# A change to a kernel

A Trainium2 kernel in raw Bass. Each change is traced through the code before it is run; then its result is given, and at the end why.

## The inputs

From the reference program:

~~~python
kernel_name = 'mk_conv_seq_d1_conv_nchw256_r2_398f8d'
_drawn_inputs = setup_inputs
def setup_inputs(seed: int=0):
    np.random.seed(seed)
    _w = jnp.asarray
    def _rec_inputs():
        import jax
        import jax.numpy as jnp
        _gk = jax.random.key(seed)
        x = -0.0002928 + 1 * jax.random.normal(jax.random.fold_in(_gk, 1), (4, 128, 32, 32), jnp.float32)
        return x
    x = _rec_inputs()
    def _L0_conv_setup():
        import jax, jax.numpy as jnp
        import numpy as np
        EPS = 1e-05
        N_GROUPS = 4
        key = jax.random.key(seed)
        ks = jax.random.split(key, 4)
        B, C, H, W = (4, 128, 32, 32)
        x = jax.random.normal(ks[0], (B, C, H, W), dtype=jnp.float32)
        gn_gamma = jnp.ones((C,), dtype=jnp.float32)
        gn_beta = jnp.zeros((C,), dtype=jnp.float32)
        w_qkv = jax.random.normal(ks[1], (3 * C, C), dtype=jnp.float32) / np.sqrt(C)
        b_qkv = jnp.zeros((3 * C,), dtype=jnp.float32)
        w_out = jax.random.normal(ks[2], (C, C), dtype=jnp.float32) / np.sqrt(C)
        b_out = jnp.zeros((C,), dtype=jnp.float32)
        return {'x': x, 'gn_gamma': gn_gamma, 'gn_beta': gn_beta, 'w_qkv': w_qkv, 'b_qkv': b_qkv, 'w_out': w_out, 'b_out': b_out}
    _L0_conv_all = _L0_conv_setup()
    _L0_conv_in = {k: v for k, v in _L0_conv_all.items() if k in ('gn_gamma', 'gn_beta', 'w_qkv', 'b_qkv', 'w_out', 'b_out')}
    del _L0_conv_all
    return {'x': x, 'L0_conv_gn_gamma': _L0_conv_in['gn_gamma'], 'L0_conv_gn_beta': _L0_conv_in['gn_beta'], 'L0_conv_w_qkv': _L0_conv_in['w_qkv'], 'L0_conv_b_qkv': _L0_conv_in['b_qkv'], 'L0_conv_w_out': _L0_conv_in['w_out'], 'L0_conv_b_out': _L0_conv_in['b_out']}
def setup_inputs(seed=0):
    import zlib
    import numpy as np
    out = dict(_drawn_inputs(seed))
    spreads = {'L0_conv_gn_gamma': (1.0, 0.2),
     'L0_conv_gn_beta': (0.0, 0.1),
     'L0_conv_b_qkv': (0.0, 0.1),
     'L0_conv_b_out': (0.0, 0.1)}
    factors = {}
    for name, (base, spread) in spreads.items():
        noise = np.random.default_rng([zlib.crc32(name.encode()), seed]).standard_normal(out[name].shape)
        drawn = base * np.exp(spread * noise) if base else spread * noise
        out[name] = jnp.asarray(drawn.astype(out[name].dtype))
    for name, factor in factors.items():
        out[name] = (out[name] * factor).astype(out[name].dtype)
    return out
~~~

## The kernel

This version passes the check below. Lines that stand in the diff are not repeated here, as marked.

~~~python
import concourse.bass as bass
from concourse import mybir
from contextlib import ExitStack
def attention_kernel(nc, x, vectors, weights, out):
    fp32 = mybir.dt.float32
    fp32r = mybir.dt.float32r
    ALU = mybir.AluOpType
    ACT = mybir.ActivationFunctionType
    AX = mybir.AxisListType
    BATCHES, C, H, W = x.shape
    N = H * W
    GROUPS = 4
    CG = C // GROUPS
    EPS = 1e-5
    SCALE = float(C) ** -0.5
    HALF = 512
    HALVES = N // HALF
    BLOCKS = N // 128
    QB = HALF // 128
# ... lines 20 to 26 stand in the diff
    ctx = ExitStack()
    with ctx:
        def sb(name, shape, dt=fp32):
            return ctx.enter_context(nc.sbuf_tensor(name, shape, dt))
        def ps(name, shape):
            return ctx.enter_context(nc.psum_tensor(name, shape, fp32))
        def sem(name):
            return ctx.enter_context(nc.semaphore(name))
        xs = sb("xs", [C, BATCHES * N])
        vecs = sb("vecs", [C, 6])
        GAMMA, BETA, BQ, BK, BV, BOUT = (vecs[:, i:i + 1] for i in range(6))
        ws = sb("ws", [128, 4, C])
# ... lines 39 to 45 stand in the diff
        bq_scaled = sb("bq_scaled", [C, 1])
# ... lines 47 to 58 stand in the diff
        y_keys = sb("y_keys", [C, N])
        q_hi, q_lo = sb("q_hi", [C, N], fp32r), sb("q_lo", [C, N], fp32r)
        k_hi, k_lo = sb("k_hi", [C, 2 * N], fp32r), sb("k_lo", [C, 2 * N], fp32r)
        v_hi, v_lo = sb("v_hi", [128, N], fp32r), sb("v_lo", [128, N], fp32r)
        neg_max = sb("neg_max", [128, BLOCKS])
        row_sum = sb("row_sum", [128, BLOCKS])
        inv_sum = sb("inv_sum", [128, BLOCKS])
        probs = sb("probs", [128, RING, N])
        pt_hi = sb("pt_hi", [128, 2, BLOCKS, HALF], fp32r)
        pt_lo = sb("pt_lo", [128, 2, BLOCKS, HALF], fp32r)
        result = sb("result", [C, 2, HALF])
        scores = ps("scores", [128, 2, N])
        turned = ps("turned", [128, 2, HALF])
# ... lines 72 to 77 stand in the diff
        s_vecs = sem("vectors_loaded")
        s_const = sem("constants_made")
        s_step = sem("dve_step")
        s_means = sem("channel_means_ready")
        s_gmean = sem("group_means_ready")
        s_spread = sem("channel_spreads_ready")
        s_gvar = sem("group_variances_ready")
        s_var_eps = sem("variance_eps_ready")
        s_rstd = sem("rstd_ready")
        s_norm = sem("norm_ready")
        s_w_hi = sem("weight_heads_ready")
        s_w_lo = sem("weight_tails_ready")
# ... lines 90 to 98 stand in the diff
        s_pj = sem("projected_ready")
        s_pj_hi = sem("projection_head_ready")
        s_pj_lo = sem("projection_tail_ready")
        s_scores = sem("scores_ready")
        s_max = sem("max_ready")
        s_exp = sem("exp_ready")
        s_inv = sem("inv_sum_ready")
        s_probs = sem("probs_normalised")
        s_turned = sem("probs_turned")
        s_pt_hi = sem("turned_head_ready")
        s_pt_lo = sem("turned_tail_ready")
        s_mixed = sem("mixed_chunk_done")
        s_result = sem("result_ready")
        s_stored = [sem("stored_even"), sem("stored_odd")]
        s_pool = sem("pool_go")
        block_ctx = ctx.enter_context(nc.Block())
        def wait(eng, s, value):
            if isinstance(value, int) and value <= 0:
                return
            eng.wait_ge(s, value)
        @block_ctx.sync
        def _(sp):
            sp.dma_start(xs[:, 0:HALF], x_v[0, :, 0:HALF]).then_inc(s_x[0], 16)
            sp.dma_start(ws[:, :, :], weights.rearrange("p (t c) -> p t c", t=4)).then_inc(s_w, 16)
            for b in range(1, BATCHES):
                sp.dma_start(xs[:, b * N:(b + 1) * N], x_v[b]).then_inc(s_x[b], 16)
            def store(b, g):
                sp.wait_ge(s_result, PAIR_GROUPS * b + g + 1)
                sp.dma_start(out_v[b, :, g * HALF:(g + 1) * HALF] if isinstance(b, int) else
                             out_v[bass.ds(b, 1), :, g * HALF:(g + 1) * HALF].rearrange("b c n -> (b c) n"),
                             result[:, g, :]).then_inc(s_stored[g], 16)
            with sp.Fori(0, BATCHES) as b:
                for g in range(PAIR_GROUPS):
                    store(b, g)
            for g in range(PAIR_GROUPS):
                sp.wait_ge(s_stored[g], 16 * BATCHES)
        @block_ctx.gpsimd
        def _(pool):
            pool.memset(ident[:, :], 0.0).then_inc(s_const, 1)
            pool.memset(group_mean[:, :], 0.0).then_inc(s_const, 1)
            pool.memset(minus_half[:, :], -0.5).then_inc(s_const, 1)
            pool.wait_ge(s_const, 3)
            pool.affine_select(out=ident[:, :], in_=ident[:, :], compare_op=ALU.not_equal, fill=1.0,
                               base=0, pattern=[[-1, 128]], channel_multiplier=1).then_inc(s_const, 1)
# ... lines 143 to 153 stand in the diff
            def normalise(b, i):
                pool.wait_ge(s_inv, BLOCKS * b + i + 1)
                pool.sem_inc(s_pool, 1)
# ... lines 157 to 174 stand in the diff
                steps(b + 1, 0, QB)
            steps(BATCHES - 1, QB, BLOCKS, last=True)
        @block_ctx.scalar
        def _(act):
            act.dma_start(xs[:, HALF:N], x_v[0, :, HALF:N]).then_inc(s_x_half, 16)
            act.dma_start(vecs[:, :], vectors).then_inc(s_vecs, 16)
            def y_head(c):
                act.wait_ge(s_y, c)
                act.wait_ge(s_pj, PJ * c - PJ + Q1 + 1)
# ... lines 184 to 190 stand in the diff
                    act.wait_ge(s_pj, PJ * c)
                act.activation(y_keys[:, :], y[:, :], ACT.Copy).then_inc(s_y_keys, 1)
            def projection_head(c, p, bank=projected):
# ... lines 194 to 203 stand in the diff
                    half = bass.ds((p - VA) * HALF, HALF)
                    act.activation(v_hi[:, half], bank, ACT.Copy).then_inc(s_pj_hi, 1)
            def exponentials(b, i):
                act.wait_ge(s_max, BLOCKS * b + i + 1)
                wait(act, s_turned, 2 * (BLOCKS * b + i - RING + 1))
                act.activation(probs[:, i % RING, :], scores[:, i % 2, :], ACT.Exp,
                               bias=neg_max[:, i:i + 1], accum_out=row_sum[:, i:i + 1]).then_inc(s_exp, 1)
            def turned_heads(b, i):
                g = i // QB
                if i % QB == 0:
                    wait(act, s_mixed, QB * (PAIR_GROUPS * b + g - 1))
                for j in range(2):
                    act.wait_ge(s_turned, 2 * (BLOCKS * b + i) + j + 1)
                    act.activation(pt_hi[:, g, j * KB:(j + 1) * KB, i % QB * 128:(i % QB + 1) * 128],
                                   turned[:, j, :].rearrange("p (k n) -> p k n", k=KB),
                                   ACT.Copy).then_inc(s_pt_hi, 1)
            act.wait_ge(s_w, 16)
            act.activation(wq_hi[:, :], WQ_T, ACT.Copy, scale=SCALE).then_inc(s_w_hi, 1)
            act.activation(wk_hi[:, :], WK_T, ACT.Copy).then_inc(s_w_hi, 1)
            act.wait_ge(s_norm, 1)
# ... lines 224 to 232 stand in the diff
            keep_y(0)
            def steps(b, lo, hi, last=False, first=False):
                for i in range(lo, hi):
# ... lines 236 to 242 stand in the diff
                    if i in (4, 7) and not last:
                        projection_head(b + 1, {4: K0, 7: Q1}[i])
                    if i + 2 < BLOCKS:
# ... lines 246 to 253 stand in the diff
            with act.Fori(0, BATCHES - 1) as b:
                steps(b, QB, BLOCKS)
                steps(b + 1, 0, QB)
            steps(BATCHES - 1, QB, BLOCKS, last=True)
        @block_ctx.vector
        def _(dve):
            steps_done = [0]
            def step(ins):
                steps_done[0] += 1
                ins.then_inc(s_step, 1)
            def own_steps():
                dve.wait_ge(s_step, steps_done[0])
            def half_stats(b, h):
                if b > 0:
                    dve.wait_ge(s_x[b], 16)
                else:
                    dve.wait_ge((s_x[0], s_x_half)[h], 16)
                step(dve.bn_stats(stats[:, b * HALVES + h, :],
                                  xs[:, b * N + h * HALF:b * N + (h + 1) * HALF]))
            def channel_stats(lo, hi):
                own_steps()
                for b in range(lo, hi):
                    mm = dve.bn_aggr(mean_var[:, b, :], stats[:, b * HALVES:(b + 1) * HALVES, :]
                                     .rearrange("p a k -> p (a k)"))
# ... lines 278 to 307 stand in the diff
            def projection_tail(c, p, bank=projected):
# ... lines 309 to 320 stand in the diff
                else:
                    half = bass.ds((p - VA) * HALF, HALF)
                    dve.tensor_tensor(v_lo[:, half], bank, v_hi[:, half].bitcast(fp32),
                                      ALU.subtract).then_inc(s_pj_lo, 1)
            def maximum(b, i):
                dve.wait_ge(s_scores, BLOCKS * b + i + 1)
                dve.tensor_reduce(neg_max[:, i:i + 1], scores[:, i % 2, :], AX.X, ALU.max,
                                  negate=True).then_inc(s_max, 1)
            def inverse_sum(b, i):
                dve.wait_ge(s_exp, BLOCKS * b + i + 1)
                dve.reciprocal(inv_sum[:, i:i + 1], row_sum[:, i:i + 1]).then_inc(s_inv, 1)
            def turned_tails(b, i):
                g = i // QB
                for j in range(2):
                    dve.wait_ge(s_pt_hi, 2 * (BLOCKS * b + i) + j + 1)
                    at = (slice(None), g, slice(j * KB, (j + 1) * KB), slice(i % QB * 128, (i % QB + 1) * 128))
                    dve.tensor_tensor(pt_lo[at], turned[:, j, :].rearrange("p (k n) -> p k n", k=KB),
                                      pt_hi[at].bitcast(fp32), ALU.subtract).then_inc(s_pt_lo, 1)
            def results(b, g, bank=mixed):
                group = PAIR_GROUPS * b + g
                dve.wait_ge(s_mixed, QB * (group + 1))
                if not isinstance(b, int) or b >= 1:
                    dve.wait_ge(s_stored[g], 16 * b)
                dve.scalar_tensor_tensor(out=result[:, g, :], in0=bank[:, :], scalar=out_bias[:, :],
                                         in1=xs[:, bass.ds(b * N + g * HALF, HALF)], op0=ALU.add,
                                         op1=ALU.add).then_inc(s_result, 1)
            half_stats(0, 0)
            half_stats(0, 1)
            channel_stats(0, 1)
            channel_spreads(0, 1, 1, projected)
            dve.wait_ge(s_w_hi, 1)
            dve.scalar_tensor_tensor(out=wq_lo[:, :], in0=WQ_T, scalar=SCALE,
                                     in1=wq_hi[:, :].bitcast(fp32), op0=ALU.mult,
                                     op1=ALU.subtract).then_inc(s_w_lo, 1)
            variances(0, 1, 1, projected)
            dve.wait_ge(s_w_hi, 2)
# ... lines 357 to 391 stand in the diff
                    ahead = (b, i + 2) if i + 2 < BLOCKS else (b + 1, i + 2 - BLOCKS)
# ... lines 393 to 404 stand in the diff
                        projection_tail(b, VA)
                    if i == 4 and not last:
                        projection_tail(b + 1, K0)
                    if i + 2 < BLOCKS or not last:
                        inverse_sum(*ahead)
                    if i == 7:
                        results(b, 0)
                    if i == 7 and not last:
# ... lines 413 to 423 stand in the diff
            steps(0, 0, QB, first=True)
            with dve.Fori(0, BATCHES - 1) as b:
                steps(b, QB, BLOCKS)
                steps(b + 1, 0, QB)
            steps(BATCHES - 1, QB, BLOCKS, last=True)
            results(BATCHES - 1, 1, projected)
        @block_ctx.tensor
# ... lines 431 to 441 stand in the diff
                pe.matmul(to, w_hi, m_lo, start=False, stop=False)
                return pe.matmul(to, w_lo, m_hi, start=False, stop=True)
            def projection(c, p, bank=projected):
                if bank is projected:
                    wait(pe, s_pj_lo, PJ * c + p)
# ... lines 447 to 453 stand in the diff
                else:
                    if p == VA:
                        pe.wait_ge(s_y_keys, c + 1)
                    for j in range(KB):
                        key = ((p - VA) * KB + j) * 128
                        mm = pe.matmul(projected[:, j * 128:(j + 1) * 128], y_keys[:, key:key + 128],
                                       wv_out[:, :], start=True, stop=True)
# ... lines 461 to 467 stand in the diff
                query = slice(i * 128, (i + 1) * 128)
                keys = [bass.ds(b % 2 * N + h * HALF, HALF) for h in range(HALVES)]
                to = [scores[:, i % 2, h * HALF:(h + 1) * HALF] for h in range(HALVES)]
                for h in range(HALVES):
                    pe.matmul(to[h], q_hi[:, query], k_hi[:, keys[h]], start=True, stop=False)
                    pe.matmul(to[h], q_hi[:, query], k_lo[:, keys[h]], start=False, stop=False)
                for h in range(HALVES):
                    mm = pe.matmul(to[h], q_lo[:, query], k_hi[:, keys[h]], start=False, stop=True)
                mm.then_inc(s_scores, 1)
            def turn(b, i):
                pe.wait_ge(s_probs, BLOCKS * b + i + 1)
                for j in range(2):
                    wait(pe, s_pt_lo, 2 * (BLOCKS * b + i - 1) + j + 1)
                    for k in range(KB):
                        key = (j * KB + k) * 128
                        mm = pe.transpose(turned[:, j, k * 128:(k + 1) * 128],
                                          probs[:, i % RING, key:key + 128], ident[:, :])
                    mm.then_inc(s_turned, 1)
            def mix(b, g, chunk, bank=mixed):
                group = PAIR_GROUPS * b + g
                if chunk == 0 and bank is mixed:
                    wait(pe, s_result, group)
                if chunk % 2 == 0:
                    pe.wait_ge(s_pt_lo, 2 * (QB * group + QB - 1) + chunk // 2 + 1)
                    if g == 0:
                        pe.wait_ge(s_pj_lo, PJ * b + (VA, VB)[chunk // 2] + 1)
                for k in range(PAIR * chunk, PAIR * (chunk + 1)):
                    channels = slice(k * 128, (k + 1) * 128)
                    pe.matmul(bank[:, :], v_hi[:, channels], pt_hi[:, g, k, :], start=(k == 0), stop=False)
                    pe.matmul(bank[:, :], v_hi[:, channels], pt_lo[:, g, k, :], start=False, stop=False)
# ... lines 498 to 506 stand in the diff
            pe.matmul(scores[:, 1, C:C + 1], WOUT_T, BV, start=True, stop=True).then_inc(s_wv, 1)
            for _ in range(WARM):
# ... lines 509 to 520 stand in the diff
                for i in range(lo, hi):
# ... lines 522 to 537 stand in the diff
                        projection(b + 1, {4: K0, 7: Q1}[i])
                    if i >= QB:
                        mix(b, 0, i - QB)
                    elif not first:
                        mix(b - 1, 1, i)
                    if i == 6 and ahead:
                        block_scores(*scored)
                    if i == 3:
                        projection(b, VB)
            steps(0, 0, QB, first=True)
            with pe.Fori(0, BATCHES - 1) as b:
                steps(b, QB, BLOCKS)
                steps(b + 1, 0, QB)
            steps(BATCHES - 1, QB, BLOCKS, last=True)
            for chunk in range(QB):
                mix(BATCHES - 1, 1, chunk, projected)
WARM = 12
PAIR_GROUPS = 2
_N = 'L0_conv_'
def kernel(**inputs):
    import numpy as _np
    import concourse.bacc as _bacc
    from concourse import mybir as _mybir
    from concourse.bass_utils import run_bass_kernel_spmd as _run
    x = _np.ascontiguousarray(inputs['x'])
    c = x.shape[1]
    wq, wk, wv = _np.asarray(inputs[_N + 'w_qkv']).reshape(3, c, c)
    bq, bk, bv = _np.asarray(inputs[_N + 'b_qkv']).reshape(3, c)
    vectors = _np.ascontiguousarray(_np.stack(
        [inputs[_N + 'gn_gamma'], inputs[_N + 'gn_beta'], bq, bk, bv, inputs[_N + 'b_out']], axis=1))
    weights = _np.ascontiguousarray(_np.concatenate(
        [wq.T, wk.T, wv, _np.asarray(inputs[_N + 'w_out']).T], axis=1))
    nc = _bacc.Bacc("TRN2", target_bir_lowering=False, num_devices=1)
    arrays, args = {}, []
    for name, a in (("x", x), ("vectors", vectors), ("weights", weights)):
        arrays[f"in_{name}_dram"] = a
        args.append(nc.dram_tensor(f"in_{name}_dram", a.shape, _mybir.dt.from_np(a.dtype), kind="ExternalInput").ap())
    args.append(nc.dram_tensor("out_0_dram", x.shape, _mybir.dt.float32, kind="ExternalOutput").ap())
    attention_kernel(nc, *args)
    r = _run(nc, [arrays], core_ids=[0])
    return r.results[0]["out_0_dram"]
~~~

## The check

Each version is built for the chip and then run in the instruction-level simulator with its race detector on. The run must end, and the outputs must be finite and agree with the reference within bounds. A version can fail by a data race, a semaphore race, a deadlock, NaN or inf, wrong values, a read of memory that it has not written, or a refusal by the build. The simulator fills memory that was never written with NaN and refuses most reads of bytes that still belong to an earlier tile.

## Change 1, to the kernel above

~~~diff
--- before.py
+++ after.py
@@ -20,7 +20,7 @@
     KB = HALF // 128
     PAIR = BLOCKS // QB
     PJ = 6
-    K0, K1, Q0, Q1, VA, VB = range(PJ)
+    K0, Q0, K1, Q1, VA, VB = range(PJ)
     RING = 4
     x_v = x.rearrange("b c h w -> b c (h w)")
     out_v = out.rearrange("b c h w -> b c (h w)")
@@ -39,7 +39,9 @@
         WQ_T, WK_T, WV, WOUT_T = (ws[:, i, :] for i in range(4))
         ident = sb("ident", [128, 128])
         group_mean = sb("group_mean", [128, 128])
+        minus_mean = sb("minus_mean", [128, 128])
         minus_half = sb("minus_half", [128, BATCHES])
+        centring = sb("centring", [128, 128])
         wq_hi, wq_lo = sb("wq_hi", [C, C], fp32r), sb("wq_lo", [C, C], fp32r)
         wk_hi, wk_lo = sb("wk_hi", [C, C], fp32r), sb("wk_lo", [C, C], fp32r)
         wv_out = sb("wv_out", [C, C])
@@ -47,12 +49,10 @@
         out_bias = sb("out_bias", [C, 1])
         stats = sb("stats", [C, BATCHES * HALVES, 6])
         mean_var = sb("mean_var", [C, BATCHES, 2])
-        dev = sb("dev", [C, BATCHES])
         spread = sb("spread", [C, BATCHES])
         var_eps = sb("var_eps", [C, BATCHES])
         rstd = sb("rstd", [C, BATCHES])
         norm_a = sb("norm_a", [C, BATCHES])
-        shift = sb("shift", [C, BATCHES])
         norm_b = sb("norm_b", [C, BATCHES])
         y = sb("y", [C, N])
         y_hi, y_lo = sb("y_hi", [C, N], fp32r), sb("y_lo", [C, N], fp32r)
@@ -72,6 +72,7 @@
         mixed = ps("mixed", [C, HALF])
         projected = ps("projected", [128, HALF])
         FIRST_BANK = (projected, mixed, turned[:, 0, :], turned[:, 1, :])
+        DEV, VARIANCE = 0, 8
         s_x = [sem(f"x_loaded{b}") for b in range(BATCHES)]
         s_x_half = sem("second_half_of_first_x_loaded")
         s_w = sem("weights_loaded")
@@ -90,9 +91,11 @@
         s_wv = sem("folded_weights_ready")
         s_wv_out = sem("folded_weights_taken")
         s_y = sem("y_ready")
-        s_y_first = sem("half_of_first_y_ready")
-        s_y_hi_first = sem("half_of_first_y_head_ready")
-        s_y_lo_first = sem("half_of_first_y_tail_ready")
+        s_y_0a = sem("first_y_left_half_ready")
+        s_y_0b = sem("first_y_right_half_ready")
+        s_y_hi_0 = sem("first_y_head_half_ready")
+        s_y_lo_0a = sem("first_y_tail_left_half_ready")
+        s_y_lo_0b = sem("first_y_tail_right_half_ready")
         s_y_hi = sem("y_head_ready")
         s_y_lo = sem("y_tail_ready")
         s_y_keys = sem("y_keys_ready")
@@ -143,11 +146,22 @@
             for g in range(GROUPS):
                 pool.wait_ge(s_const, 4 + g)
                 pool.memset(group_mean[g * CG:(g + 1) * CG, g * CG:(g + 1) * CG], 1.0 / CG).then_inc(s_const, 1)
+            pool.wait_ge(s_const, 4 + GROUPS)
+            pool.tensor_tensor(centring[:, :], ident[:, :], group_mean[:, :], ALU.subtract).then_inc(s_const, 1)
+            pool.tensor_scalar(minus_mean[:, :], group_mean[:, :], -1.0, None, ALU.mult).then_inc(s_const, 1)
             def rstd_of(lo, hi, n):
                 pool.wait_ge(s_var_eps, n)
                 pool.tensor_tensor(rstd[:, lo:hi], var_eps[:, lo:hi], minus_half[:, lo:hi],
                                    ALU.pow).then_inc(s_rstd, 1)
+            def normalised_second():
+                pool.wait_ge(s_norm, 2)
+                pool.wait_ge(s_y_lo_0a, 1)
+                pool.wait_ge(s_y_lo_0b, 1)
+                pool.wait_ge(s_y_keys, 1)
+                pool.tensor_scalar(y[:, :], xs[:, N:2 * N], norm_a[:, 1:2], norm_b[:, 1:2],
+                                   ALU.mult, ALU.add).then_inc(s_y, 1)
             def y_tail(c):
+                pool.wait_ge(s_y, c)
                 pool.wait_ge(s_y_hi, c)
                 pool.tensor_tensor(y_lo[:, :], y[:, :], y_hi[:, :].bitcast(fp32),
                                    ALU.subtract).then_inc(s_y_lo, 1)
@@ -157,18 +171,28 @@
                 pool.tensor_scalar(probs[:, i % RING, :], probs[:, i % RING, :], inv_sum[:, i:i + 1], 1.0,
                                    ALU.mult, ALU.mult).then_inc(s_probs, 1)
             rstd_of(0, 1, 1)
+            right = slice(HALF, N)
+            pool.wait_ge(s_norm, 1)
+            pool.tensor_scalar(y[:, right], xs[:, right], norm_a[:, 0:1], norm_b[:, 0:1],
+                               ALU.mult, ALU.add).then_inc(s_y_0b, 1)
+            pool.wait_ge(s_y_0b, 1)
+            pool.wait_ge(s_y_hi_0, 2)
+            pool.tensor_tensor(y_lo[:, right], y[:, right], y_hi[:, right].bitcast(fp32),
+                               ALU.subtract).then_inc(s_y_lo_0b, 1)
             normalise(0, 0)
             normalise(0, 1)
             def steps(b, lo, hi, last=False, first=False):
                 for i in range(lo, hi):
-                    if i == 3:
-                        y_tail(b + 1)
                     if i + 2 < BLOCKS:
                         normalise(b, i + 2)
                     elif not last:
                         normalise(b + 1, i + 2 - BLOCKS)
-                    if first and i == 1:
+                    if first and i == 0:
                         rstd_of(1, BATCHES, 2)
+                    if first and i == 2:
+                        normalised_second()
+                    if i == 3:
+                        y_tail(b + 1)
             steps(0, 0, QB, first=True)
             with pool.Fori(0, BATCHES - 1) as b:
                 steps(b, QB, BLOCKS)
@@ -184,7 +208,8 @@
                 act.activation(y_hi[:, :], y[:, :], ACT.Copy).then_inc(s_y_hi, 1)
             def keep_y(c):
                 if isinstance(c, int):
-                    act.wait_ge(s_y_first, HALVES)
+                    act.wait_ge(s_y_0a, 1)
+                    act.wait_ge(s_y_0b, 1)
                 else:
                     act.wait_ge(s_y, c)
                 if not isinstance(c, int) or c >= 1:
@@ -194,10 +219,10 @@
                 act.wait_ge(s_pj, PJ * c + p + 1)
                 bank = bank[:, 0:HALF]
                 if p in (K0, K1):
-                    half = bass.ds(c % 2 * N + (p - K0) * HALF, HALF)
+                    half = bass.ds(c % 2 * N + (p - K0) // 2 * HALF, HALF)
                     act.activation(k_hi[:, half], bank, ACT.Identity, bias=BK).then_inc(s_pj_hi, 1)
                 elif p in (Q0, Q1):
-                    half = bass.ds((p - Q0) * HALF, HALF)
+                    half = bass.ds((p - Q0) // 2 * HALF, HALF)
                     act.activation(q_hi[:, half], bank, ACT.Identity,
                                    bias=bq_scaled[:, :]).then_inc(s_pj_hi, 1)
                 else:
@@ -224,9 +249,9 @@
             for h in range(HALVES):
                 half = slice(h * HALF, (h + 1) * HALF)
                 act.activation(y_hi[:, half], xs[:, half], ACT.Identity, scale=norm_a[:, 0:1],
-                               bias=norm_b[:, 0:1]).then_inc(s_y_hi_first, 1)
+                               bias=norm_b[:, 0:1]).then_inc(s_y_hi_0, 1)
             act.wait_ge(s_w_lo, 3)
-            for p in (K0, K1, Q0, Q1):
+            for p in (K0, Q0, K1, Q1):
                 projection_head(0, p, FIRST_BANK[p])
             exponentials(0, 0)
             exponentials(0, 1)
@@ -236,7 +261,9 @@
                     if i == 4:
                         projection_head(b, VB)
                     if i in (5, 6) and not last:
-                        projection_head(b + 1, {5: K1, 6: Q0}[i])
+                        projection_head(b + 1, {5: Q0, 6: K1}[i])
+                    if i == 3:
+                        y_head(b + 1)
                     turned_heads(b, i)
                     if i == 2:
                         projection_head(b, VA)
@@ -246,8 +273,6 @@
                         exponentials(b, i + 2)
                     elif not last:
                         exponentials(b + 1, i + 2 - BLOCKS)
-                    if i == 2:
-                        y_head(b + 1)
                     if i == 4 and not last:
                         keep_y(b + 1)
             steps(0, 0, QB)
@@ -278,30 +303,28 @@
                     mm.then_inc(s_means, 1)
             def channel_spreads(lo, hi, n, sums):
                 dve.wait_ge(s_gmean, n)
-                step(dve.tensor_tensor(dev[:, lo:hi], mean_var[:, lo:hi, 0], sums[:, lo:hi], ALU.subtract))
-                own_steps()
-                step(dve.tensor_tensor(spread[:, lo:hi], dev[:, lo:hi], dev[:, lo:hi], ALU.mult))
-                own_steps()
-                dve.tensor_tensor(spread[:, lo:hi], spread[:, lo:hi], mean_var[:, lo:hi, 1],
-                                  ALU.add).then_inc(s_spread, 1)
+                for b in range(lo, hi):
+                    deviation = sums[:, DEV + b:DEV + b + 1]
+                    mm = dve.scalar_tensor_tensor(out=spread[:, b:b + 1], in0=deviation, scalar=deviation,
+                                                  in1=mean_var[:, b, 1:2], op0=ALU.mult, op1=ALU.add)
+                    mm.then_inc(s_spread, 1)
             def variances(lo, hi, n, sums):
                 dve.wait_ge(s_gvar, n)
-                dve.tensor_scalar(var_eps[:, lo:hi], sums[:, 8 + lo:8 + hi], EPS, None,
+                dve.tensor_scalar(var_eps[:, lo:hi], sums[:, VARIANCE + lo:VARIANCE + hi], EPS, None,
                                   ALU.add).then_inc(s_var_eps, 1)
-            def coefficients(lo, hi, n, sums):
+            def coefficients(lo, hi, n, minus_means):
                 dve.wait_ge(s_rstd, n)
                 step(dve.tensor_scalar(norm_a[:, lo:hi], rstd[:, lo:hi], GAMMA, None, ALU.mult))
                 own_steps()
-                step(dve.tensor_tensor(shift[:, lo:hi], norm_a[:, lo:hi], sums[:, lo:hi], ALU.mult))
-                own_steps()
-                dve.tensor_scalar(norm_b[:, lo:hi], shift[:, lo:hi], -1.0, BETA,
-                                  ALU.mult, ALU.add).then_inc(s_norm, 1)
-                dve.wait_ge(s_norm, n)
+                for b in range(lo, hi):
+                    mm = dve.scalar_tensor_tensor(out=norm_b[:, b:b + 1], in0=minus_means[:, b:b + 1], scalar=norm_a[:, b:b + 1],
+                                                  in1=BETA, op0=ALU.mult, op1=ALU.add)
+                    if b == hi - 1:
+                        mm.then_inc(s_norm, 1)
+                    else:
+                        step(mm)
             def normalised(c, source):
-                if isinstance(c, int) and c == 1:
-                    dve.wait_ge(s_y_lo_first, HALVES)
-                else:
-                    dve.wait_ge(s_y_lo, c - 1)
+                dve.wait_ge(s_y_lo, c - 1)
                 dve.wait_ge(s_y_keys, c)
                 dve.tensor_scalar(y[:, :], xs[:, bass.ds(source * N, N)], norm_a[:, bass.ds(source, 1)],
                                   norm_b[:, bass.ds(source, 1)], ALU.mult, ALU.add).then_inc(s_y, 1)
@@ -309,12 +332,12 @@
                 dve.wait_ge(s_pj_hi, PJ * c + p + 1)
                 bank = bank[:, 0:HALF]
                 if p in (K0, K1):
-                    half = bass.ds(c % 2 * N + (p - K0) * HALF, HALF)
+                    half = bass.ds(c % 2 * N + (p - K0) // 2 * HALF, HALF)
                     dve.scalar_tensor_tensor(out=k_lo[:, half], in0=bank, scalar=BK,
                                              in1=k_hi[:, half].bitcast(fp32), op0=ALU.add,
                                              op1=ALU.subtract).then_inc(s_pj_lo, 1)
                 elif p in (Q0, Q1):
-                    half = bass.ds((p - Q0) * HALF, HALF)
+                    half = bass.ds((p - Q0) // 2 * HALF, HALF)
                     dve.scalar_tensor_tensor(out=q_lo[:, half], in0=bank, scalar=bq_scaled[:, :],
                                              in1=q_hi[:, half].bitcast(fp32), op0=ALU.add,
                                              op1=ALU.subtract).then_inc(s_pj_lo, 1)
@@ -357,35 +380,33 @@
             dve.tensor_tensor(wk_lo[:, :], WK_T, wk_hi[:, :].bitcast(fp32),
                               ALU.subtract).then_inc(s_w_lo, 1)
             dve.wait_ge(s_vecs, 16)
+            coefficients(0, 1, 1, mixed)
+            left = slice(0, HALF)
+            dve.wait_ge(s_norm, 1)
+            dve.tensor_scalar(y[:, left], xs[:, left], norm_a[:, 0:1], norm_b[:, 0:1],
+                              ALU.mult, ALU.add).then_inc(s_y_0a, 1)
             dve.tensor_scalar(bq_scaled[:, :], BQ, SCALE, None, ALU.mult).then_inc(s_w_lo, 1)
-            coefficients(0, 1, 1, projected)
-            for h in range(HALVES):
-                half = slice(h * HALF, (h + 1) * HALF)
-                dve.tensor_scalar(y[:, half], xs[:, half], norm_a[:, 0:1], norm_b[:, 0:1],
-                                  ALU.mult, ALU.add).then_inc(s_y_first, 1)
-            for h in range(HALVES):
-                half = slice(h * HALF, (h + 1) * HALF)
-                dve.wait_ge(s_y_first, h + 1)
-                dve.wait_ge(s_y_hi_first, h + 1)
-                dve.tensor_tensor(y_lo[:, half], y[:, half], y_hi[:, half].bitcast(fp32),
-                                  ALU.subtract).then_inc(s_y_lo_first, 1)
+            dve.wait_ge(s_y_0a, 1)
+            dve.wait_ge(s_y_hi_0, 1)
+            dve.tensor_tensor(y_lo[:, left], y[:, left], y_hi[:, left].bitcast(fp32),
+                              ALU.subtract).then_inc(s_y_lo_0a, 1)
             dve.wait_ge(s_wv, 1)
             dve.tensor_copy(wv_out[:, :], scores[:, 1, 0:C]).then_inc(s_wv_out, 1)
             dve.tensor_tensor(out_bias[:, :], scores[:, 1, C:C + 1], BOUT, ALU.add).then_inc(s_wv_out, 1)
             half_stats(1, 0)
             half_stats(1, 1)
             projection_tail(0, K0, FIRST_BANK[K0])
-            half_stats(2, 0)
+            projection_tail(0, Q0, FIRST_BANK[Q0])
             projection_tail(0, K1, FIRST_BANK[K1])
-            projection_tail(0, Q0, FIRST_BANK[Q0])
-            half_stats(2, 1)
-            half_stats(3, 0)
             maximum(0, 0)
             projection_tail(0, Q1, FIRST_BANK[Q1])
+            half_stats(2, 0)
             inverse_sum(0, 0)
             maximum(0, 1)
+            half_stats(2, 1)
+            inverse_sum(0, 1)
+            half_stats(3, 0)
             half_stats(3, 1)
-            inverse_sum(0, 1)
             channel_stats(1, BATCHES)
             def steps(b, lo, hi, last=False, first=False):
                 for i in range(lo, hi):
@@ -393,12 +414,12 @@
                     if i == 4:
                         projection_tail(b, VB)
                     if i == 6 and not last:
-                        projection_tail(b + 1, Q0)
+                        projection_tail(b + 1, K1)
                         turned_tails(b, i)
                     if i + 2 < BLOCKS or not last:
                         maximum(*ahead)
                     if i == 5 and not last:
-                        projection_tail(b + 1, K1)
+                        projection_tail(b + 1, Q0)
                     if i != 6 or last:
                         turned_tails(b, i)
                     if i == 2:
@@ -413,11 +434,10 @@
                         projection_tail(b + 1, Q1)
                     if first and i == 0:
                         channel_spreads(1, BATCHES, 2, mixed)
+                        variances(1, BATCHES, 2, mixed)
                     if first and i == 1:
-                        variances(1, BATCHES, 2, mixed)
-                    if first and i == 2:
-                        coefficients(1, BATCHES, 2, mixed)
-                    if i == 2:
+                        coefficients(1, BATCHES, 2, projected)
+                    if i == 2 and not first:
                         normalised(b + 1, (b + 1) % BATCHES)
                     if i == 3 and not first:
                         results(b - 1, 1)
@@ -431,11 +451,13 @@
         def _(pe):
             def group_means(lo, hi, sums):
                 pe.wait_ge(s_means, hi)
-                pe.matmul(sums[:, lo:hi], group_mean[:, :], mean_var[:, lo:hi, 0],
+                pe.matmul(sums[:, DEV + lo:DEV + hi], centring[:, :], mean_var[:, lo:hi, 0],
                           start=True, stop=True).then_inc(s_gmean, 1)
-            def group_variances(lo, hi, n, sums):
-                pe.wait_ge(s_spread, n)
-                pe.matmul(sums[:, 8 + lo:8 + hi], group_mean[:, :], spread[:, lo:hi],
+            def group_variances(lo, hi, sums, minus_means):
+                pe.matmul(minus_means[:, lo:hi], minus_mean[:, :], mean_var[:, lo:hi, 0],
+                          start=True, stop=True)
+                pe.wait_ge(s_spread, hi)
+                pe.matmul(sums[:, VARIANCE + lo:VARIANCE + hi], group_mean[:, :], spread[:, lo:hi],
                           start=True, stop=True).then_inc(s_gvar, 1)
             def split_product(to, w_hi, w_lo, m_hi, m_lo):
                 pe.matmul(to, w_hi, m_hi, start=True, stop=False)
@@ -447,7 +469,7 @@
                 if p == K0 and not isinstance(c, int):
                     pe.wait_ge(s_y_lo, c)
                 if p in (K0, K1, Q0, Q1):
-                    h = (p - K0) % 2
+                    h = p // 2
                     w_hi, w_lo = (wk_hi, wk_lo) if p in (K0, K1) else (wq_hi, wq_lo)
                     half = slice(h * HALF, (h + 1) * HALF)
                     mm = split_product(bank[:, 0:HALF], w_hi[:, :], w_lo[:, :], y_hi[:, half], y_lo[:, half])
@@ -461,7 +483,7 @@
                 mm.then_inc(s_pj, 1)
             def block_scores(b, i):
                 if i == 0:
-                    pe.wait_ge(s_pj_lo, PJ * b + Q0 + 1)
+                    pe.wait_ge(s_pj_lo, PJ * b + K1 + 1)
                 if i == QB:
                     pe.wait_ge(s_pj_lo, PJ * b + Q1 + 1)
                 wait(pe, s_exp, BLOCKS * b + i - 1)
@@ -498,9 +520,9 @@
                     mm = pe.matmul(bank[:, :], v_lo[:, channels], pt_hi[:, g, k, :], start=False,
                                    stop=(k == BLOCKS - 1))
                 mm.then_inc(s_mixed, 1)
-            pe.wait_ge(s_const, 4 + GROUPS)
+            pe.wait_ge(s_const, 6 + GROUPS)
             group_means(0, 1, projected)
-            group_variances(0, 1, 1, projected)
+            group_variances(0, 1, projected, mixed)
             pe.wait_ge(s_w, 16)
             pe.wait_ge(s_vecs, 16)
             pe.matmul(scores[:, 1, 0:C], WV, WOUT_T, start=True, stop=True)
@@ -509,12 +531,38 @@
                 pe.transpose(scores[:, 0, 0:128], ident[:, :], ident[:, :])
             pe.wait_ge(s_norm, 1)
             pe.wait_ge(s_w_lo, 2)
-            pe.wait_ge(s_y_lo_first, 1)
-            projection(0, K0, FIRST_BANK[K0])
-            pe.wait_ge(s_y_lo_first, 2)
-            for p in (K1, Q0, Q1):
-                projection(0, p, FIRST_BANK[p])
-            block_scores(0, 0)
+            halves = [slice(h * HALF, (h + 1) * HALF) for h in range(HALVES)]
+            to = [bank[:, 0:HALF] for bank in FIRST_BANK]
+            def head_products(p, w_hi, w_lo):
+                pe.matmul(to[p], w_hi[:, :], y_hi[:, halves[p // 2]], start=True, stop=False)
+                pe.matmul(to[p], w_lo[:, :], y_hi[:, halves[p // 2]], start=False, stop=False)
+            def tail_product(p, w_hi):
+                pe.matmul(to[p], w_hi[:, :], y_lo[:, halves[p // 2]], start=False, stop=True).then_inc(s_pj, 1)
+            pe.wait_ge(s_y_hi_0, 1)
+            head_products(K0, wk_hi, wk_lo)
+            head_products(Q0, wq_hi, wq_lo)
+            pe.wait_ge(s_y_lo_0a, 1)
+            tail_product(K0, wk_hi)
+            tail_product(Q0, wq_hi)
+            pe.wait_ge(s_y_hi_0, 2)
+            head_products(K1, wk_hi, wk_lo)
+            pe.wait_ge(s_y_lo_0b, 1)
+            tail_product(K1, wk_hi)
+            head_products(Q1, wq_hi, wq_lo)
+            tail_product(Q1, wq_hi)
+            to = [scores[:, 0, half] for half in halves]
+            query = slice(0, 128)
+            pe.wait_ge(s_pj_hi, Q0 + 1)
+            pe.matmul(to[0], q_hi[:, query], k_hi[:, halves[0]], start=True, stop=False)
+            pe.wait_ge(s_pj_lo, K0 + 1)
+            pe.matmul(to[0], q_hi[:, query], k_lo[:, halves[0]], start=False, stop=False)
+            pe.wait_ge(s_pj_hi, K1 + 1)
+            pe.matmul(to[1], q_hi[:, query], k_hi[:, halves[1]], start=True, stop=False)
+            pe.wait_ge(s_pj_lo, Q0 + 1)
+            pe.matmul(to[0], q_lo[:, query], k_hi[:, halves[0]], start=False, stop=True)
+            pe.matmul(to[1], q_lo[:, query], k_hi[:, halves[1]], start=False, stop=False)
+            pe.wait_ge(s_pj_lo, K1 + 1)
+            pe.matmul(to[1], q_hi[:, query], k_lo[:, halves[1]], start=False, stop=True).then_inc(s_scores, 1)
             pe.wait_ge(s_wv_out, 2)
             block_scores(0, 1)
             def steps(b, lo, hi, last=False, first=False):
@@ -522,16 +570,17 @@
                     scored = (b, i + 2) if i + 2 < BLOCKS else (b + 1, i + 2 - BLOCKS)
                     ahead = i + 2 < BLOCKS or not last
                     if i == 6 and not last:
-                        projection(b + 1, Q0)
+                        projection(b + 1, K1)
                     elif ahead:
                         block_scores(*scored)
                     if i == 5 and not last:
-                        projection(b + 1, K1)
+                        projection(b + 1, Q0)
                     turn(b, i)
                     if first and i == 0:
                         group_means(1, BATCHES, mixed)
-                    if first and i == 1:
-                        group_variances(1, BATCHES, 2, mixed)
+                        group_variances(1, BATCHES, mixed, projected)
+                    if first and i == 2:
+                        pe.wait_ge(s_norm, 2)
                     if i == 2:
                         projection(b, VA)
                     if i in (4, 7) and not last:
~~~

### Trace

1. Hunks in order.
 - Indices: `K0, Q0, K1, Q1, VA, VB` = 0..5.
 - SBUF: adds `minus_mean` and `centring`, drops `dev` and `shift`. Columns `DEV, VARIANCE = 0, 8`.
 - Semaphores: `s_y_0a`, `s_y_0b`, `s_y_hi_0`, `s_y_lo_0a`, `s_y_lo_0b` replace the three `*_first`.
 - Pool: makes the two matrices, writes the right half of the first y and y_lo, and writes the second y (`normalised_second`). `y_tail` and `rstd_of` move.
 - ACT: new waits, `//2` half indices, Q0 and K1 swap steps, `y_head` moves to i == 3.
 - DVE: spread read from PSUM, `coefficients` from `minus_means`, left half of y only, new order of stats and tails.
 - PE: centring and minus-mean matmuls, hand-ordered first projections and first scores, a wait on `s_norm` 2.

2. Constants. `s_const` reaches 3 by memsets, 4 by `affine_select`, 8 by the four group memsets. Pool waits 8, so `ident` and `group_mean` are complete, then adds 9 and 10. PE waits `6 + GROUPS` = 10. Every writer is covered. The operands are SBUF, legal for Pool. The new space is 1 KiB per partition less the two small removals, far from a limit.

3. First statistics. `centring` is symmetric, so `sums[:, 0]` = mean minus group mean. The spread is deviation × deviation + variance, one `s_spread` per batch: 1 after batch 0, 4 after the rest. PE waits `s_spread` at `hi`, 1 then 4. These agree.
 Is the operand legal? `in0=deviation, scalar=deviation` are both PSUM and in1 is SBUF. The Trainium skill's PSUM page allows one PSUM tensor input on VectorE and says pointer scalars do not count. There is one tensor input, so it is legal.

4. Sign and dependencies of `norm_b`. `minus_mean` = −group_mean, so `minus_means * norm_a + BETA` is right. in0 is PSUM, scalar and in1 are SBUF, all starting at partition 0. `own_steps()` stands between `norm_a` and its use. The removed `step` calls lower `steps_done` together with the increments, since the count is made in the same `step`; no stale target results. The minus-mean matmul carries no increment, but PE issues it before the `s_gvar` matmul, and the skill's TensorE page says matmuls complete in program order. The chain gvar, var_eps, rstd orders it before the read.

5. Do banks collide? Batch 0: DEV and VARIANCE in `projected`, minus means in `mixed`. While DVE reads `projected`, PE writes only `mixed`; VARIANCE waits for `s_spread`. PE overwrites both in the first projections only after `s_norm` 1, which follows the last DVE reads. Closed.
 Batches 1..3 at i = 0: DEV in `mixed`, minus means in `projected`. By then PE has waited `s_pj_lo` 3, so K0 (`projected`), Q0 (`mixed`) and K1 (`turned[:, 0]`) are read by both engines, DVE having waited `s_pj_hi`. `coefficients(1, 4, 2, projected)` reads `projected` at DVE i = 1. The next PE write there is `projection(0, VA)` at i = 2, behind `pe.wait_ge(s_norm, 2)`, printed before it. The last of three reads carries that increment, on a FIFO engine. `mixed` is next written by `mix(0, 0, 0)` at i = 4, after the same wait.
 `turned[:, 1]` (Q1): `turn(0, 0)` waits `s_probs` 1, which needs `s_inv` 1, which DVE issues after `projection_tail(0, Q1)`. Ordered.

6. First y. Left by DVE (`s_y_0a`), right by Pool (`s_y_0b`): disjoint columns. Pool reads `norm_a`, `norm_b` and `xs` after `s_norm` 1, which follows both half loads through `half_stats`. ACT writes y_hi left then right (`s_y_hi_0` 1, 2); DVE takes 1, Pool takes 2. Each also waits for its own y write. `keep_y(0)` waits for both halves. No read precedes its writer.

7. First projections. K0 and Q0 use y_hi after 1, and y_lo left after `s_y_lo_0a`; K1 and Q1 after `s_y_hi_0` 2 and `s_y_lo_0b`. The four go to four separate banks, so no `start=True` clears another's bits. `tail_product` increments in the order K0, Q0, K1, Q1, so `s_pj` 1..4 equals p + 1 for the ACT heads. `bq_scaled` is now later, but ACT waits `s_w_lo` 3; PE needs only the two weight tails and waits 2.

8. First scores. `to[0]`: q_hi·k_hi start, q_hi·k_lo, q_lo·k_hi stop. `to[1]`: q_hi·k_hi start, q_lo·k_hi, q_hi·k_lo stop. All six products occur once. Waits: `s_pj_hi` 2 (K0, Q0 heads), `s_pj_lo` 1 (k_lo left), `s_pj_hi` 3 (k_hi right), `s_pj_lo` 2 (q_lo), `s_pj_lo` 3 (k_lo right). Each matches. Rebinding `to` comes after the last `tail_product`. `scores[:, 1]` is reused only after `s_wv_out` 2.

9. Second y. Before rewriting y, Pool waits `s_norm` 2, `s_y_lo_0a`, `s_y_lo_0b` and `s_y_keys` 1: all old readers outside y_hi, which came from `xs`. `xs[:, N:2N]` was awaited by `half_stats(1, ...)`, ahead of `s_norm` 2. The `norm_b[:, 1]` write carries only `s_step`; it precedes the batch-3 write on FIFO DVE.
 Two engines now raise `s_y`: could a wait be met by the wrong one? Pool gives 1. DVE's c = 2 waits `s_y_lo` 1 and `s_y_keys` 2, both after the consumers of 1. For c = 3 likewise. No ambiguity.
 y_hi(1) waits `s_y` 1 and `s_pj` 4; y_lo(1) waits `s_y_hi` 1. PE's readers are done.

10. Is there a cycle at the start? PE i = 0 stops at `s_spread` 4. DVE reaches the spreads after `maximum(0, 2)`, `turned_tails(0, 0)` and `inverse_sum(0, 2)`; these need scores 3 and `turn(0, 0)`, already issued. Pool: `normalise(0, 2)` needs `s_inv` 3, before the spreads, then `rstd_of(1, 4, 2)` after `variances` at DVE i = 0. DVE i = 1 coefficients get `s_rstd` 2. PE i = 2 has issued scores 5 before waiting `s_norm` 2. ACT i = 3 waits `s_y` 1 from Pool i = 2, which needs `s_inv` 5, from `exponentials(0, 4)` at ACT i = 2. Pool i = 3 `normalise(0, 5)` needs ACT i = 3 after `y_head(1)`, then `y_tail(1)`; PE waits for it only at i = 4. No cycle.

11. Middle batch, b = 1. DVE i = 2 of batch 1 runs `normalised(2, 2)` with `s_y_lo` 1 and `s_y_keys` 2 (ACT i = 4 of batch 0); ACT i = 3 then waits `s_y` 2 and `s_pj` 10, given at PE i = 7 of batch 0. Steps 4, 5, 6, 7 give K0, Q0, K1, Q1 on PE, ACT and DVE alike, matching indices 0..3. Halves: p // 2 = 0, 0, 1, 1; `(p - K0) // 2` and `(p - Q0) // 2` agree.
 Does Q0 one step earlier overwrite q still in use? At i = 5 PE issues `block_scores(b, 7)` first, using columns 896 on; blocks 0..3 are past. Block 0 of the next batch waits `K1 + 1` = 3, covering K0, Q0, K1.
 Last trip: `y_head(4)` and `y_tail(4)` are fed by `normalised(4, 0)`; nothing waits further.

12. No fault was found. The riskiest access is `projection(0, VA)` into `projected` while the minus means lie there; `pe.wait_ge(s_norm, 2)` closes it. The remaining doubt is a builder rule on the PSUM pointer scalar, which the printed rules permit. The forecast is a pass.

Verdict before the run: it passes the check (chance of passing: 88 in 100).

### Result

The version passed the check.

## Why change 1 passed

A near version failed with a data race:

~~~text
PsumBankConflict: PSUM bank conflict (core 0): DVE READ(projected) and the earlier PE WRITE(projected) both use PSUM bank 7, partitions 0-31, and nothing orders them: the earlier instruction is PE instruction #2 and engine DVE is only synchronized with PE instructions through #1.
Prior Instruction I-893 :  PE Matmult out=[dt.float32@projected_set+8:[[512, 128], [1, 1]]] in=[dt.float32@mean_var_set:[[8, 128], [2, 1]], dt.float32@minus_mean_set:[[128, 128], [1, 128]]] start_tensor_calc=True stop_tensor_calc=True tile_size=(128, 128) tile_position=(0, 0) 
[cut]
~~~

From that version to this one:

~~~diff
--- before.py
+++ after.py
@@ -73,5 +73,5 @@
         projected = ps("projected", [128, HALF])
         FIRST_BANK = (projected, mixed, turned[:, 0, :], turned[:, 1, :])
-        DEV, MINUS_MEAN, VARIANCE = 0, 8, 16
+        DEV, VARIANCE = 0, 8
         s_x = [sem(f"x_loaded{b}") for b in range(BATCHES)]
         s_x_half = sem("second_half_of_first_x_loaded")
@@ -313,11 +313,11 @@
                 dve.tensor_scalar(var_eps[:, lo:hi], sums[:, VARIANCE + lo:VARIANCE + hi], EPS, None,
                                   ALU.add).then_inc(s_var_eps, 1)
-            def coefficients(lo, hi, n, sums):
+            def coefficients(lo, hi, n, minus_means):
                 dve.wait_ge(s_rstd, n)
                 step(dve.tensor_scalar(norm_a[:, lo:hi], rstd[:, lo:hi], GAMMA, None, ALU.mult))
                 own_steps()
                 for b in range(lo, hi):
-                    mm = dve.scalar_tensor_tensor(out=norm_b[:, b:b + 1], in0=sums[:, MINUS_MEAN + b:MINUS_MEAN + b + 1],
-                                                  scalar=norm_a[:, b:b + 1], in1=BETA, op0=ALU.mult, op1=ALU.add)
+                    mm = dve.scalar_tensor_tensor(out=norm_b[:, b:b + 1], in0=minus_means[:, b:b + 1], scalar=norm_a[:, b:b + 1],
+                                                  in1=BETA, op0=ALU.mult, op1=ALU.add)
                     if b == hi - 1:
                         mm.then_inc(s_norm, 1)
@@ -381,5 +381,5 @@
                               ALU.subtract).then_inc(s_w_lo, 1)
             dve.wait_ge(s_vecs, 16)
-            coefficients(0, 1, 1, projected)
+            coefficients(0, 1, 1, mixed)
             left = slice(0, HALF)
             dve.wait_ge(s_norm, 1)
@@ -437,5 +437,5 @@
                         variances(1, BATCHES, 2, mixed)
                     if first and i == 1:
-                        coefficients(1, BATCHES, 2, mixed)
+                        coefficients(1, BATCHES, 2, projected)
                     if i == 2 and not first:
                         normalised(b + 1, (b + 1) % BATCHES)
@@ -454,6 +454,6 @@
                 pe.matmul(sums[:, DEV + lo:DEV + hi], centring[:, :], mean_var[:, lo:hi, 0],
                           start=True, stop=True).then_inc(s_gmean, 1)
-            def group_variances(lo, hi, sums):
-                pe.matmul(sums[:, MINUS_MEAN + lo:MINUS_MEAN + hi], minus_mean[:, :], mean_var[:, lo:hi, 0],
+            def group_variances(lo, hi, sums, minus_means):
+                pe.matmul(minus_means[:, lo:hi], minus_mean[:, :], mean_var[:, lo:hi, 0],
                           start=True, stop=True)
                 pe.wait_ge(s_spread, hi)
@@ -523,5 +523,5 @@
             pe.wait_ge(s_const, 6 + GROUPS)
             group_means(0, 1, projected)
-            group_variances(0, 1, projected)
+            group_variances(0, 1, projected, mixed)
             pe.wait_ge(s_w, 16)
             pe.wait_ge(s_vecs, 16)
@@ -579,5 +579,7 @@
                     if first and i == 0:
                         group_means(1, BATCHES, mixed)
-                        group_variances(1, BATCHES, mixed)
+                        group_variances(1, BATCHES, mixed, projected)
+                    if first and i == 2:
+                        pe.wait_ge(s_norm, 2)
                     if i == 2:
                         projection(b, VA)
~~~

The easiest break is the unsignalled minus-mean matmul. PE issues it straight after the centring matmul, while DVE, released by `dve.wait_ge(s_gmean, n)`, reads `deviation` from `sums`. That wait covers PE instruction #1 only.

The near version wrote both into `sums`. Its message names the write at `projected_set+8`, from `minus_mean`, as PE instruction #2, and a DVE read of `projected` in bank 7. The reader is likely the `deviation` operand, as its text is cut.

Different columns do not help. The message and the Trainium skill's PSUM page both judge by bank and 32-partition quadrant.

Here `group_variances(0, 1, projected, mixed)` puts the write in another bank, and the later batches use `mixed, projected`. The next PE write to the DEV bank follows `pe.wait_ge(s_spread, hi)`.

The swap needs a further guard. `coefficients(1, BATCHES, 2, projected)` reads the bank that `projection(b, VA)` writes at i == 2, so `pe.wait_ge(s_norm, 2)` stands before it. Removing that wait alone was not run.

The trace in hindsight. The forecast was right. Step 5 decided it: "While DVE reads `projected`, PE writes only `mixed`; VARIANCE waits for `s_spread`" holds in its first half the separation that the near version lacked (the near version had the `s_spread` wait too), and the step also closed the later swap with `s_norm` 2. Step 4 supplied the completion order that lets the `s_gvar` increment cover the minus-mean matmul. The result settles the doubt of step 12 about the PSUM pointer scalar for this build and simulator only; for the chip, the skill's PSUM page says pointer scalars do not count.

To carry over. When a change adds a matmul between a signalled PE write and the wait for its reader, check that its output lies in another PSUM bank or quadrant than the data being read. When results move to a different bank, check that bank's next writer for a wait on their last reader.
